# A change to a kernel

A Trainium2 kernel in Tile. Each change is traced through the code before it is run; then its result is given, and at the end why.

## The inputs

From the reference program:

~~~python
kernel_name = 'mk_recurrent_d1_jaxref_r8_94d95e'
~~~

The reference program's inputs, by name, type and shape:

~~~text
L0_attn_x: float32 [4, 512, 256]
L0_attn_Wq: float32 [256, 2048]
L0_attn_Wk: float32 [256, 512]
L0_attn_Wv: float32 [256, 512]
L0_attn_Wo: float32 [2048, 256]
L0_ffn_gate_w: float32 [16, 256]
L0_ffn_w_gate_up: float32 [16, 256, 352]
L0_ffn_w_down: float32 [16, 176, 256]
L0_ffn_shared_gate_up: float32 [256, 704]
L0_ffn_shared_down: float32 [352, 256]
~~~

## The kernel

This version passes the check below.

~~~python
import math
from collections import defaultdict
from contextlib import ExitStack
from functools import partial
import concourse.bass as bass
import concourse.tile as tile
from concourse import mybir
from concourse.bass import ts
from concourse.masks import make_identity
from concourse._compat import with_exitstack
F32 = mybir.dt.float32
U32 = mybir.dt.uint32
I32 = mybir.dt.int32
AF = mybir.ActivationFunctionType
ALU = mybir.AluOpType
AX = mybir.AxisListType
PSUM = bass.MemoryType.PSUM
P = 128
THETA = 10000.0
SCALE_BASE = 64
NEG = -1.0e30
HIGHEST = 3.0e38
@with_exitstack
def kernel_body(
    ctx: ExitStack,
    tc: tile.TileContext,
    x: bass.AP,
    w_q: bass.AP,
    w_k: bass.AP,
    w_v: bass.AP,
    w_o: bass.AP,
    gate_w: bass.AP,
    w_gate_up: bass.AP,
    w_down: bass.AP,
    sh_gate_up: bass.AP,
    sh_down: bass.AP,
    rope: bass.AP,
    out: bass.AP,
):
    nc = tc.nc
    ET = mybir.EngineType
    B, S, D = x.shape
    HD = rope.shape[1]
    NH = w_q.shape[1] // HD
    NKV = w_k.shape[1] // HD
    GRP = NH // NKV
    E = gate_w.shape[0]
    I = w_down.shape[1]
    SI = sh_down.shape[0]
    K = 2
    assert HD == P and S % P == 0 and S <= 512 and D % P == 0
    NC = D // P
    NQ = S // P
    NT = B * NQ
    HQ = NQ // 2
    SCALE = 1.0 / math.sqrt(HD)
    NB = NT * K + E - 1
    NB0 = NT * K + E // 2
    IB = P // 2
    IA = I - IB
    assert IA <= P <= I and P == 2 * IB
    NS = -(-SI // P)
    SC = -(-SI // NS)
    xf = x.flatten_outer_dims().rearrange("(n p) d -> p n d", p=P)
    of = out.flatten_outer_dims().rearrange("(n p) d -> p n d", p=P)
    xs_d = tc.dram_tile([NB * P, D], F32, name="xs_d")
    ys_d = tc.dram_tile([NB * P, D], F32, name="ys_d")
    s_d = tc.dram_tile([(B - 1) * S, D], F32, name="s_d")
    sf_d = s_d.rearrange("(n p) d -> p n d", p=P)
    VH, EH = NKV * HD // 2, E // 2
    VW = VH + EH
    v_d = tc.dram_tile([(B - 1) * S, 2 * VW], F32, name="v_d")
    pt_d = [tc.dram_tile([P, NQ * (NQ + 1) // 2 * P], F32, name=f"pt_d{k}") for k in range(2)]
    vf_d = v_d.rearrange("(n p) (h v) -> p n h v", p=P, h=2)
    const = ctx.enter_context(tc.tile_pool(name="const", bufs=1))
    keep = ctx.enter_context(tc.tile_pool(name="keep", bufs=1))
    small = ctx.enter_context(tc.tile_pool(name="small", bufs=3))
    wat = ctx.enter_context(tc.tile_pool(name="wat", bufs=1))
    w2 = ctx.enter_context(tc.tile_pool(name="w2", bufs=2))
    ps_pr = ctx.enter_context(tc.tile_pool(name="ps_pr", bufs=2, space=PSUM))
    ps_sc = ctx.enter_context(tc.tile_pool(name="ps_sc", bufs=2, space=PSUM))
    ps_tr = ctx.enter_context(tc.tile_pool(name="ps_tr", bufs=2, space=PSUM))
    ps_o = ctx.enter_context(tc.tile_pool(name="ps_o", bufs=1, space=PSUM))
    ps_s = ctx.enter_context(tc.tile_pool(name="ps_s", bufs=1, space=PSUM))
    xn = keep.tile([P, NT, D], F32, name="xn")
    xnT = keep.tile([P, NC, NT * P], F32, name="xnT")
    s_sb = keep.tile([P, NQ, D], F32, name="s_sb")
    mv = keep.tile([P, NQ, 2], F32, name="mv")
    rstd = keep.tile([P, NT], F32, name="rstd")
    mean = keep.tile([P, NT], F32, name="mean")
    wts = keep.tile([P, K, NT], F32, name="wts")
    slot = keep.tile([P, K, NT], U32, name="slot")
    blk = keep.tile([1, NB + 1], I32, name="blk")
    hT_all = [keep.tile([P, 2, P], F32, name=f"hT{k}") for k in range(2)]
    wk = wat.tile([P, NC, NKV * HD], F32, name="wk")
    wq = wat.tile([P, NC, NH * HD], F32, name="wq")
    wo = wat.tile([P, NH, D], F32, name="wo")
    rp = wat.tile([P, 4, S], F32, name="rp")
    sgu = wat.tile([P, NC, 2 * SI], F32, name="sgu")
    sd = wat.tile([P, NS, D], F32, name="sd")
    rt_stack, fe_stack = ExitStack(), ExitStack()
    rt = rt_stack.enter_context(tc.tile_pool(name="rt", bufs=1))
    gw = rt.tile([E, D], F32, name="gw")
    wv = rt.tile([P, NC, 2, VW], F32, name="wv")
    def load_wq(q, engine=nc.sync):
        return engine.dma_start(
            wq[:, :, ts(q, GRP * HD)],
            w_q[:, ts(q, GRP * HD)].rearrange("(c p) n -> p c n", p=P),
        )
    def behind(first, *loads):
        for i in loads:
            tc.add_manual_dep(
                i.ins, first.ins.name,
                mybir.DependencyInfo(
                    mybir.DependencyClass.Sync, mybir.DependencyReason.SCHED_ONLY
                ),
                reason="pace",
            )
    for n in range(NQ):
        (nc.sync, nc.scalar)[n % 2].dma_start(xn[:, n, :], xf[:, n, :])
    nc.sync.dma_start(wk, w_k.rearrange("(c p) n -> p c n", p=P))
    load_wq(0)
    nc.sync.dma_start(rp[:, 2:], rope[2:].rearrange("k p s -> p k s"))
    nc.sync.dma_start(gw, gate_w)
    for k in range(2):
        nc.sync.dma_start(
            wv[:, :, k, :VH], w_v[:, ts(k, VH)].rearrange("(c p) n -> p c n", p=P)
        )
    nc.sync.dma_start(rp[:, :2], rope[:2].rearrange("k p s -> p k s"))
    nc.sync.dma_start(sgu, sh_gate_up.rearrange("(c p) j -> p c j", p=P))
    load_wq(1)
    for b in range(1, B):
        nc.sync.dma_start(xn[:, ts(b, NQ), :], xf[:, ts(b, NQ), :])
    def zeros(a, lo, hi):
        return nc.gpsimd.dma_start(
            a[lo * P : hi * P, :].rearrange("(b p) d -> p b d", p=P),
            zero.unsqueeze(1).to_broadcast([P, hi - lo, D]),
        )
    def load_wo(q):
        return nc.gpsimd.dma_start(
            wo[:, ts(q, GRP), :],
            w_o[ts(q, GRP * HD), :].rearrange("(h p) n -> p h n", p=P),
        )
    def load_last():
        for c in range(NS):
            m = min(SC, SI - c * SC)
            nc.gpsimd.dma_start(sd[:m, c, :], sh_down[c * SC : c * SC + m, :])
        return zeros(ys_d, NB0, NB)
    zero = const.tile([P, D], F32, name="zero")
    nc.gpsimd.memset(zero, 0.0)
    ident = const.tile([P, P], F32, name="ident")
    make_identity(nc, ident)
    mask = wat.tile([P, S], F32, name="mask")
    nc.gpsimd.memset(mask, 0.0)
    nc.gpsimd.affine_select(
        out=mask, in_=mask, compare_op=ALU.is_ge, fill=NEG,
        base=S - P, pattern=[[-1, S]], channel_multiplier=1,
    )
    QU = P // GRP
    mask4 = wat.tile([P, S], F32, name="mask4")
    nc.gpsimd.memset(mask4, 0.0)
    nc.gpsimd.affine_select(
        out=mask4[:QU], in_=mask4[:QU], compare_op=ALU.is_ge, fill=NEG,
        base=S - QU, pattern=[[-1, S]], channel_multiplier=1,
    )
    for h in range(1, GRP):
        nc.gpsimd.tensor_copy(mask4[ts(h, QU), S - QU :], mask4[:QU, S - QU :])
    eps_t = const.tile([P, 1], F32, name="eps_t")
    nc.gpsimd.memset(eps_t, 1e-5)
    for hT in hT_all:
        nc.gpsimd.memset(hT[:IB, 1, :], 0.0)
    iota_e = rt.tile([P, E], F32, name="iota_e")
    nc.gpsimd.iota(
        iota_e, pattern=[[1, E]], base=0, channel_multiplier=0,
        allow_small_or_imprecise_dtypes=True,
    )
    before = rt.tile([P, P], F32, name="before")
    nc.gpsimd.memset(before, 1.0)
    nc.gpsimd.affine_select(
        out=before, in_=before, compare_op=ALU.is_gt, fill=0.0,
        base=0, pattern=[[1, P]], channel_multiplier=-1,
    )
    ones = rt.tile([P, P], F32, name="ones")
    nc.gpsimd.memset(ones, 1.0)
    steps = rt.tile([P, NT], F32, name="steps")
    nc.gpsimd.iota(
        steps, pattern=[[P, NT]], base=0, channel_multiplier=0,
        allow_small_or_imprecise_dtypes=True,
    )
    iota_b = rt.tile([1, NB], F32, name="iota_b")
    nc.gpsimd.iota(
        iota_b, pattern=[[1, NB]], base=0, channel_multiplier=0,
        allow_small_or_imprecise_dtypes=True,
    )
    def norm_first():
        r = rstd[:, :NQ]
        nc.scalar.activation(r[:, 0:1], eps_t, AF.Sqrt)
        for n in range(NQ):
            st = small.tile([P, nc.vector.BN_STATS_DIM], F32, name="st")
            nc.vector.bn_stats(st, xn[:, n, :])
            nc.vector.bn_aggr(mv[:, n, :], st)
            if n % HQ == HQ - 1:
                h = slice(n + 1 - HQ, n + 1)
                nc.scalar.activation(r[:, h], mv[:, h, 1], AF.Sqrt, bias=eps_t)
        for n in range(NQ):
            if n % HQ == 0:
                nc.vector.reciprocal(r[:, n : n + HQ], r[:, n : n + HQ])
            nc.vector.tensor_scalar(
                xn[:, n, :], xn[:, n, :], mv[:, n, 0:1], rstd[:, n : n + 1],
                ALU.subtract, ALU.mult,
            )
    def stats_of(n):
        for f, a in ((AF.Copy, mean), (AF.Square, rstd)):
            junk = rt.tile([P, D], F32, name="junk")
            kw = dict(scale=-1.0 / D) if f == AF.Copy else dict(bias=mean[:, n : n + 1])
            nc.scalar.activation(junk, xn[:, n, :], f, accum_out=a[:, n : n + 1], **kw)
    def halved(a, t, w, total):
        while w > 1:
            w //= 2
            o = t[:, :, :w] if w > 1 else total.unsqueeze(2)
            nc.gpsimd.tensor_add(o, a[:, :, :w], a[:, :, w : 2 * w])
            a = t
    def stats_of_last():
        b = B - 1
        x, m = xn[:, ts(b, NQ), :], mean[:, ts(b, NQ)]
        t = rt.tile([P, NQ, D // 2], F32, name="halves")
        d = rt.tile([P, NQ, D], F32, name="differences")
        halved(x, t, D, m)
        nc.gpsimd.tensor_scalar_mul(m, m, -1.0 / D)
        for n in range(NQ):
            nc.gpsimd.tensor_scalar_add(d[:, n, :], x[:, n, :], m[:, n : n + 1])
        nc.gpsimd.tensor_mul(d, d, d)
        halved(d, t, D, rstd[:, ts(b, NQ)])
    def deviations():
        r = rstd[:, NQ:]
        nc.scalar.activation(r, r, AF.Sqrt, bias=eps_t, scale=1.0 / D)
    def norms():
        r, m = rstd[:, NQ:], mean[:, NQ:]
        nc.vector.reciprocal(r, r)
        nc.gpsimd.tensor_mul(m, m, r)
        for n in range(NQ, NT):
            nc.gpsimd.tensor_scalar(
                xn[:, n, :], xn[:, n, :], rstd[:, n : n + 1], mean[:, n : n + 1],
                ALU.mult, ALU.add,
            )
    def turn(b, c):
        tp = ps_tr.tile([P, S], F32, name="tp")
        for t in range(NQ):
            nc.tensor.transpose(tp[:, ts(t, P)], xn[:, b * NQ + t, ts(c, P)], ident)
        nc.scalar.copy(xnT[:, c, ts(b, S)], tp)
    def turn_first():
        tps = [ps_tr.tile([P, S], F32, name="tp") for _ in range(NC)]
        for t in range(NQ):
            for c in range(NC):
                nc.tensor.transpose(tps[c][:, ts(t, P)], xn[:, t, ts(c, P)], ident)
        for c in range(NC):
            copy = (nc.scalar.copy, nc.vector.tensor_copy)[c % 2]
            paced.append(copy(xnT[:, c, :S], tps[c]))
    upto = rt.tile([P, E, E], F32, name="upto")
    nc.gpsimd.memset(upto, 1.0)
    nc.gpsimd.affine_select(
        out=upto, in_=upto, compare_op=ALU.is_ge, fill=0.0,
        base=0, pattern=[[1, E], [-1, E]], channel_multiplier=0,
    )
    full = [P, NT, E]
    lg = rt.tile(full, F32, name="r_lg")
    top = rt.tile([P, NT], F32, name="r_top")
    tot = rt.tile([P, NT], F32, name="r_tot")
    m8 = rt.tile([P, NT, 8], F32, name="r_m8")
    i8 = rt.tile([P, NT, 8], U32, name="r_i8")
    idx = rt.tile([P, NT, 8], F32, name="r_idx")
    pick = [rt.tile(full, F32, name=f"r_p{k}") for k in range(K)]
    both = rt.tile(full, F32, name="junk")
    run = rt.tile(full, F32, name="r_run")
    pos = rt.tile(full, F32, name="r_pos")
    def router_weights():
        tp = ps_tr.tile([P, S], F32, name="tp")
        for c in range(NC):
            nc.tensor.transpose(tp[:, ts(c, E)], gw[:, ts(c, P)], ident[:E, :E])
        nc.scalar.copy(
            wv[:, :, :, VH:], tp[:, : NC * E].rearrange("p (c h e) -> p c h e", c=NC, h=2)
        )
    def route_exp(b):
        r, shape = ts(b, NQ), [P, NQ, E]
        nc.vector.tensor_reduce(top[:, r], lg[:, r, :], AX.X, ALU.max)
        nc.vector.tensor_tensor(
            lg[:, r, :], lg[:, r, :], top[:, r].unsqueeze(2).to_broadcast(shape), ALU.subtract
        )
        nc.scalar.activation(lg[:, r, :], lg[:, r, :], AF.Exp)
    def route_top(b, h):
        r, shape = ts(b, NQ), [P, NQ, E]
        if h == 0:
            nc.vector.tensor_reduce(tot[:, r], lg[:, r, :], AX.X, ALU.add)
            nc.vector.reciprocal(tot[:, r], tot[:, r])
            nc.vector.tensor_tensor(
                lg[:, r, :], lg[:, r, :], tot[:, r].unsqueeze(2).to_broadcast(shape), ALU.mult
            )
        for n in range(b * NQ + h * HQ, b * NQ + (h + 1) * HQ):
            nc.vector.max(m8[:, n, :], lg[:, n, :])
            nc.vector.max_index(i8[:, n, :], m8[:, n, :], lg[:, n, :])
    def route_pick(b):
        r, shape = ts(b, NQ), [P, NQ, E]
        nc.vector.tensor_copy(idx[:, r, :], i8[:, r, :])
        ie = iota_e.unsqueeze(1).to_broadcast(shape)
        for k in range(K):
            nc.vector.tensor_copy(wts[:, k, r], m8[:, r, k])
            nc.vector.tensor_tensor(
                pick[k][:, r, :], ie, idx[:, r, k : k + 1].to_broadcast(shape), ALU.is_equal
            )
        nc.vector.tensor_add(both[:, r, :], pick[0][:, r, :], pick[1][:, r, :])
        for n in range(b * NQ, (b + 1) * NQ):
            if n:
                nc.vector.tensor_add(run[:, n, :], run[:, n - 1, :], both[:, n, :])
            else:
                nc.vector.tensor_copy(run[:, n, :], both[:, n, :])
    def route_slots():
        nc.gpsimd.tensor_sub(pos, run, both)
        cn = ps_tr.tile([P, 2, E], F32, name="tp")
        nc.tensor.matmul(cn[:, 0, :], before, run[:, NT - 1, :], start=True, stop=True)
        nc.tensor.matmul(cn[:, 1, :], ones, run[:, NT - 1, :], start=True, stop=True)
        cnt = rt.tile([P, 2, E], F32, name="r_cnt")
        nc.scalar.copy(cnt, cn)
        yield
        sq = [P, E, NT]
        cmp = rt.tile(sq, F32, name="gw")
        nc.vector.tensor_tensor(
            cmp, cnt[:, 1, :].unsqueeze(2).to_broadcast(sq),
            steps.unsqueeze(1).to_broadcast(sq), ALU.is_gt,
        )
        nb = rt.tile([P, E], F32, name="r_nb")
        nc.vector.tensor_reduce(nb, cmp, AX.X, ALU.add)
        yield
        cum = rt.tile([P, E, E], F32, name="halves")
        nc.vector.tensor_tensor(
            cum, nb.unsqueeze(1).to_broadcast([P, E, E]), upto, ALU.mult
        )
        end = rt.tile([P, E], F32, name="r_end")
        nc.vector.tensor_reduce(end, cum, AX.X, ALU.add)
        yield
        base = rt.tile([P, E], F32, name="r_base")
        nc.vector.tensor_sub(base, end, nb)
        nc.vector.scalar_tensor_tensor(
            base, base, float(P), cnt[:, 0, :], ALU.mult, ALU.add
        )
        nc.gpsimd.tensor_tensor(pos, pos, base.unsqueeze(1).to_broadcast(full), ALU.add)
        for k in range(K):
            nc.gpsimd.tensor_mul(pick[k], pick[k], pos)
        yield
        sf = rt.tile([P, K, NT], F32, name="r_sf")
        for k in range(K):
            nc.vector.tensor_reduce(sf[:, k, :], pick[k], AX.X, ALU.add)
        nc.vector.tensor_copy(slot, sf)
        yield
        wide = [1, NB, E]
        le = rt.tile(wide, F32, name="differences")
        nc.vector.tensor_tensor(
            le, iota_b.unsqueeze(2).to_broadcast(wide),
            end[0:1, :].unsqueeze(1).to_broadcast(wide), ALU.is_ge,
        )
        yield
        ex = rt.tile([1, NB], F32, name="r_ex")
        nc.vector.tensor_reduce(ex, le, AX.X, ALU.add)
        nc.vector.tensor_scalar_min(ex, ex, float(E - 1))
        nc.vector.tensor_copy(blk[:, :NB], ex)
        nc.vector.tensor_copy(blk[:, NB:], end[0:1, E - 1 :])
    scattered, paced = [], []
    def scatter(n):
        for k in range(K):
            i = nc.gpsimd.indirect_dma_start(
                out=xs_d,
                out_offset=bass.IndirectOffsetOnAxis(ap=slot[:, k, n : n + 1], axis=0),
                in_=xn[:, n, :], in_offset=None,
            )
            behind(paced[-1], i)
            for j in scattered:
                tc.declare_no_dep(i.ins, j.ins, reason="no two pairs have the same slot")
            scattered.append(i)
    wg_t, wd_t, xsT_t, hT_t = {}, {}, {}, {}
    wd_rows = bass.AP(w_down.tensor, w_down.offset, [[I * D, E], [D, P], [(I - P) * D, 2], [1, D]])
    def silu_times(h, g, u):
        nc.scalar.activation(h, g, AF.Tanh, scale=0.5)
        nc.vector.scalar_tensor_tensor(h, h, 1.0, g, ALU.add, ALU.mult)
        nc.vector.scalar_tensor_tensor(h, h, 0.5, u, ALU.mult, ALU.mult)
    def block_xs(i, n):
        xs = fe.tile([P, 2, D], F32, name="xs", bufs=1)
        nc.sync.dma_start(xs[:, :n, :], xs_d[i * P : (i + n) * P, :].rearrange("(n p) d -> p n d", p=P))
        for k in range(n):
            xsT_t[i + k] = xs[:, k, :]
    def block_load(i, copy=nc.gpsimd.tensor_copy):
        e = nc.sync.value_load(blk[0:1, i : i + 1], min_val=0, max_val=E - 1)
        wg = fe.tile([P, NC, 2, I], F32, name="wg", bufs=3)
        nc.sync.dma_start(
            wg.rearrange("p c t j -> p (c t j)"),
            w_gate_up[bass.ds(e, 1)].rearrange("o (p c) j -> p (o c j)", c=NC),
        )
        wb = fe.tile([P, NC, 2 * IB], F32, name="wb", bufs=2)
        copy(
            wb.rearrange("p c (t j) -> p (c t) j", t=2),
            wg.rearrange("p c t j -> p (c t) j")[:, :, IA:],
        )
        wg_t[i] = wg, wb
        wd_t[i] = fe.tile([P, 2, D], F32, name="wd", bufs=4)
        nc.sync.dma_start(wd_t[i], wd_rows[bass.ds(e, 1)].rearrange("o p c d -> p (o c) d"))
    def block_tokens(i, n):
        tp = ps_tr.tile([P, S], F32, name="tp")
        xsT = fe.tile([P, 2, NC, P], F32, name="xsT")
        for k in range(n):
            xs = xsT_t[i + k]
            for c in range(NC):
                nc.tensor.transpose(tp[:, ts(k * NC + c, P)], xs[:, c::NC], ident)
            xsT_t[i + k] = xsT[:, k]
        nc.scalar.copy(
            xsT[:, :n].rearrange("p n c t -> p (n c t)"), tp[:, : n * NC * P]
        )
    def block_hidden(i, pool, name):
        xsT, (wg, wb) = xsT_t.pop(i), wg_t.pop(i)
        gu = pool.tile([P, 3, P], F32, name=name)
        for k, m in enumerate((IA, IA, P)):
            for c in range(NC):
                w = wg[:, c, k, :IA] if k < 2 else wb[:, c, :]
                nc.tensor.matmul(
                    gu[:m, k, :], w, xsT[:, c, :], start=(c == 0), stop=(c == NC - 1)
                )
        hT = hT_all[i % 2]
        silu_times(hT[:IA, 0, :], gu[:IA, 0, :], gu[:IA, 1, :])
        silu_times(hT[IB:, 1, :], gu[:IB, 2, :], gu[IB:, 2, :])
        hT_t[i] = hT
    def spare(i):
        if i % 2:
            return ps_s.tile([P, D], F32, name="s")
        return ps_tr.tile([P, D], F32, name="tp")
    ys_t = []
    def block_down(i, n):
        hT, wd = hT_t.pop(i), wd_t.pop(i)
        y = ps_tr.tile([P, D], F32, name="tp")
        for c, m in enumerate((IA, P)):
            nc.tensor.matmul(y, hT[:m, c, :], wd[:m, c, :], start=(c == 0), stop=(c == 1))
        if not ys_t:
            ys_t.append([fe.tile([P, 2, D], F32, name="ys", bufs=1), 0])
        ys, k = ys_t[0]
        nc.scalar.copy(ys[:, k, :], y)
        ys_t[0][1] = k + 1
        if k == n - 1:
            ys_t.pop()
            lo = i + 1 - n
            nc.sync.dma_start(
                ys_d[lo * P : (i + 1) * P, :].rearrange("(n p) d -> p n d", p=P),
                ys[:, :n, :],
            )
    def more_blocks():
        n = nc.values_load(
            blk[0:1, NB : NB + 1], engines=[ET.PE, ET.DVE, ET.Activation, ET.SP],
            min_val=0, max_val=NB,
        )
        with tc.If(n > NB0, label="more"):
            for i in range(NB0, NB):
                block_xs(i, 1)
                block_load(i, nc.scalar.copy)
                block_tokens(i, 1)
                block_hidden(i, *PR)
                block_down(i, 1)
    hsT_t = {}
    def shared_hidden(b, c):
        if c == 0:
            hsT_t[b] = w2.tile([P, NS, S], F32, name="hsT", bufs=1)
        m = min(SC, SI - c * SC)
        g, u = [ps_tr.tile([P, S], F32, name="tp") for _ in range(2)]
        for o, ps in ((0, g), (SI, u)):
            for d in range(NC):
                nc.tensor.matmul(
                    ps[:m], sgu[:, d, o + c * SC : o + c * SC + m], xnT[:, d, ts(b, S)],
                    start=(d == 0), stop=(d == NC - 1),
                )
        silu_times(hsT_t[b][:m, c, :], g[:m], u[:m])
    def shared_down(b, t):
        y = spare(t)
        for c in range(NS):
            m = min(SC, SI - c * SC)
            nc.tensor.matmul(
                y, hsT_t[b][:m, c, ts(t, P)], sd[:m, c, :],
                start=(c == 0), stop=(c == NS - 1),
            )
        nc.scalar.copy(xn[:, b * NQ + t, :], y)
    yk_t = {}
    def gather(n):
        for k in range(K):
            yk_t[n, k] = f2.tile([P, D], F32, name="yk", bufs=6)
            nc.gpsimd.indirect_dma_start(
                out=yk_t[n, k], out_offset=None, in_=ys_d,
                in_offset=bass.IndirectOffsetOnAxis(ap=slot[:, k, n : n + 1], axis=0),
            )
    def combine(n):
        for k in range(K):
            nc.vector.scalar_tensor_tensor(
                xn[:, n, :], yk_t.pop((n, k)), wts[:, k, n : n + 1], xn[:, n, :],
                ALU.mult, ALU.add,
            )
    gth_t, xr_t, sr_t = {}, {}, {}
    def half(b, h):
        return slice(b * NQ + h * HQ, b * NQ + (h + 1) * HQ)
    def gate_tanh(b, h):
        gth_t[b, h] = f2.tile([P, HQ, D], F32, name="gth", bufs=1)
        nc.scalar.activation(gth_t[b, h], xn[:, half(b, h), :], AF.Tanh, scale=0.5)
    def gate(b, h):
        g, t = xn[:, half(b, h), :], gth_t.pop((b, h))
        if b < B - 1:
            nc.gpsimd.tensor_scalar(t, t, 0.5, 0.5, ALU.mult, ALU.add)
            nc.gpsimd.tensor_mul(g, g, t)
        else:
            nc.vector.scalar_tensor_tensor(g, t, 1.0, g, ALU.add, ALU.mult)
    def reload(b, h):
        xr_t[b, h] = f2.tile([P, HQ, D], F32, name="xr", bufs=3)
        nc.gpsimd.dma_start(xr_t[b, h], xf[:, half(b, h), :])
        if b < B - 1:
            sr_t[b, h] = f2.tile([P, HQ, D], F32, name="sr", bufs=2)
            nc.gpsimd.dma_start(sr_t[b, h], sf_d[:, half(b, h), :])
    def finish(b, h):
        g = xn[:, half(b, h), :]
        nc.gpsimd.tensor_mul(g, g, sr_t.pop((b, h)))
        nc.gpsimd.tensor_add(g, g, xr_t.pop((b, h)))
        nc.gpsimd.dma_start(of[:, half(b, h), :], g)
    def finish_last(h):
        g, s = xn[:, half(B - 1, h), :], s_sb[:, ts(h, HQ), :]
        nc.vector.scalar_tensor_tensor(s, g, 0.5, s, ALU.mult, ALU.mult)
        nc.vector.tensor_add(s, s, xr_t.pop((B - 1, h)))
    G = B * NH
    PO, PS, TP, PR = (ps_o, "po"), (ps_s, "s"), (ps_tr, "tp"), (ps_pr, "pr")
    v_sb, kT, qT, prob, sums_t, oT = {}, {}, {}, {}, {}, {}
    AHEAD = 2
    def keys(g):
        return (g + AHEAD) % GRP == 0 and g + AHEAD < G
    def plain(g):
        return not keys(g) and (12 <= g < S1_0 + 1 or E1 + 2 * NS <= g < GT + 2)
    def value(b, t, *banks):
        n = b * NQ + t
        if b:
            v = rt.tile([P, 2, VW], F32, name="v_st", bufs=2)
        else:
            if t == 0:
                v_sb[b] = w2.tile([P, NQ, 2, VW], F32, name="v_sb", bufs=1)
            v = v_sb[b][:, t]
        for k, (pool, name) in enumerate(banks):
            pv = pool.tile([P, VW], F32, name=name)
            for c in range(NC):
                nc.tensor.matmul(
                    pv, xnT[:, c, ts(n, P)], wv[:, c, k, :], start=(c == 0), stop=(c == NC - 1)
                )
            nc.scalar.copy(v[:, k, :], pv)
        nc.gpsimd.tensor_copy(lg[:, n, :].rearrange("p (h e) -> p h e", h=2), v[:, :, VH:])
        if b:
            nc.gpsimd.dma_start(vf_d[:, n - NQ], v)
    def reload_values(b):
        pool = w2 if b < B - 1 else f2
        v_sb[b] = pool.tile([P, NQ, 2, VW], F32, name="v_sb", bufs=1)
        for t in range(NQ):
            nc.sync.dma_start(v_sb[b][:, t], vf_d[:, (b - 1) * NQ + t])
    def rotated(b, w, h, cs, sn, out):
        pr = ps_pr.tile([P, S], F32, name="pr")
        for c in range(NC):
            nc.tensor.matmul(
                pr, w[:, c, ts(h, HD)], xnT[:, c, ts(b, S)],
                start=(c == 0), stop=(c == NC - 1),
            )
            if c == NC - 1:
                hh = HD // 2
                t2 = w2.tile([P, S], F32, name="rot2")
                nc.scalar.copy(t2[:hh], pr[hh:])
                nc.scalar.copy(t2[hh:], pr[:hh])
            yield
        nc.vector.tensor_mul(t2, t2, rp[:, sn, :])
        yield
        nc.vector.tensor_mul(pr, pr, rp[:, cs, :])
        yield
        if len(out.shape) > 2:
            pr, t2 = [t.rearrange("p (b q) -> p b q", q=QU) for t in (pr, t2)]
        nc.vector.tensor_add(out, pr, t2)
        yield
    def project(g):
        b, h = divmod(g, NH)
        if h % GRP == 0:
            kT[b, h // GRP] = w2.tile([P, S], F32, name="kT")
            yield from rotated(b, wk, h // GRP, 2, 3, kT[b, h // GRP])
            qT[g // GRP] = w2.tile([P, GRP * S], F32, name="qT")
        j, q = g % GRP, qT[g // GRP]
        if g < G - GRP:
            q = q.rearrange("p (b h q) -> p b h q", h=GRP, q=QU)[:, :, j, :]
        else:
            q = q[:, ts(j, S)]
        yield from rotated(b, wq, h, 0, 1, q)
    off = [P * i * (i + 1) // 2 for i in range(NQ + 1)]
    GT = G - 3
    def slots_of(i):
        last = NQ - 1
        return [(range(i + 1), i, NQ - 1)] if i < last else [
            (range(last), last, NQ - 1), (range(last, NQ), 2 * NQ - 1, 1)
        ]
    place = {(j, i): a + k * d for i in range(NQ) for js, a, d in slots_of(i) for k, j in enumerate(js)}
    assert sorted(place.values()) == list(range(NQ * (NQ + 1) // 2))
    NP = len(place)
    QB = P // 32
    prob_t = [w2.tile([P, off[NQ]], F32, name=f"prob{k}", bufs=1) for k in range(2)]
    def no_probabilities():
        for pb in prob_t:
            behind(paced[-1], nc.gpsimd.memset(pb, 0.0))
    def width(g, i):
        return i * P + (g % GRP + 1) * QU if g < G - GRP else (i + 1) * P
    def score(g, i):
        b, h = divmod(g, NH)
        q, k = divmod(g, GRP)
        if i == 0:
            pb = prob_t[g % 2]
            if g == G - 1:
                pb = w2.tile([P, off[NQ]], F32, name="turned", bufs=2)
            elif GRP <= g < G - GRP and k < 2:
                for j in range(1, NQ + 1):
                    lo = off[j] - P + (k + 1) * QU
                    nc.gpsimd.memset(pb[:, lo : lo + 2 * QU], 0.0)
            mx = small.tile([P, NQ], F32, name="mx")
            prob[g] = (pb, mx)
        pb, mx = prob[g]
        w = width(g, i)
        pool, name = ps_sc, "sc"
        if plain(g + 2):
            pool, name = (TP, (ps_sc, "sc"), (ps_sc, "sc"), PR)[i]
        elif i == 0 and g < GT:
            pool, name = TP if plain(g + 1) else PO
        elif i == NQ - 1 and g < GT and not E0 < g + 2 < E1:
            pool, name = PS
        sc = pool.tile([P, S], F32, name=name)
        nc.tensor.matmul(
            sc[:, :w], qT[q][:, ts(i * GRP + k if g < G - GRP else k * NQ + i, P)],
            kT[b, h // GRP][:, :w], start=True, stop=True,
        )
        nc.vector.tensor_tensor_reduce(
            pb[:, off[i] : off[i] + w], sc[:, :w], (mask4 if g < G - GRP else mask)[:, S - w :],
            -SCALE, HIGHEST, ALU.add, ALU.min, mx[:, i : i + 1],
        )
    def exponents(g, i):
        pb, mx = prob[g]
        if i == 0:
            sums_t[g] = small.tile([P, NQ], F32, name="sums")
        pi = pb[:, off[i] : off[i] + width(g, i)]
        nc.scalar.activation(
            pi, pi, AF.Exp, bias=mx[:, i : i + 1], scale=-1.0,
            accum_out=sums_t[g][:, i : i + 1],
        )
    def inverted(g):
        pb, sums = prob[g][0], sums_t.pop(g)
        ri = small.tile([P, NQ], F32, name="ri")
        nc.vector.reciprocal(ri, sums)
        prob[g] = (pb, ri)
    def normalise(g, i):
        if g >= GT and i == 0:
            inverted(g)
        pb, ri = prob[g]
        pi = pb[:, off[i] : off[i] + width(g, i)]
        if g < GT or i == NQ - 1:
            nc.scalar.activation(pi, pi, AF.Copy, scale=ri[:, i : i + 1])
        else:
            nc.vector.tensor_scalar_mul(pi, pi, ri[:, i : i + 1])
    pT_t = {}
    def transposed(g, i):
        if i == 0:
            pT_t[g] = w2.tile([P, NP, P], F32, name="pT", bufs=2)
        pb = prob[g][0]
        tp = ps_tr.tile([P, S], F32, name="tp")
        for j in range(i + 1):
            nc.tensor.transpose(
                tp[:, ts(j, P)], pb[:, off[i] + j * P : off[i] + (j + 1) * P], ident
            )
        for js, a, d in slots_of(i):
            nc.scalar.copy(
                pT_t[g][:, a : a + d * (len(js) - 1) + 1 : d, :],
                tp[:, js[0] * P : (js[-1] + 1) * P].rearrange("p (j q) -> p j q", q=P),
            )
    bT_t = {}
    def turned(g, i):
        if g not in bT_t:
            bT_t[g] = w2.tile([P, QB, NP, 32], F32, name="turned", bufs=2)
        pb = prob[g][0]
        for js, a, d in slots_of(i):
            nc.vector.transpose(
                bT_t[g][:, :, a : a + d * (len(js) - 1) + 1 : d, :].rearrange("p m j q -> p j m q"),
                pb[:, off[i] + js[0] * P : off[i] + (js[-1] + 1) * P].rearrange(
                    "p (j m k) -> p j m k", m=QB, k=32
                ),
            )
    def sent(g):
        bT = bT_t.pop(g).rearrange("p m i q -> p m (i q)")
        d = pt_d[g % 2].rearrange("(m k) (a c) -> a k m c", k=32, a=QB)
        for a in range(QB):
            nc.sync.dma_start(d[a], bT[ts(a, 32)])
    def brought(g):
        pT_t[g] = w2.tile([P, QB, NP, 32], F32, name="pT", bufs=2)
        nc.sync.dma_start(pT_t[g].rearrange("p a i q -> p (a i q)"), pt_d[g % 2])
    def weigh(g):
        b, h = divmod(g, NH)
        pT = pT_t.pop(g)
        po = ps_o.tile([P, S], F32, name="po")
        k, lo = divmod(h // GRP * HD, VH)
        for j in range(NQ):
            a = place[j, j]
            n = a + NQ - j
            if g < GT:
                o = po.rearrange("p (a i q) -> p a i q", a=QB, q=32)[:, :, j:, :]
                r = pT[:, :, a:n, :]
            else:
                o, r = po[:, j * P :], pT[:, a:n, :]
            nc.tensor.matmul(
                o, v_sb[b][:, j, k, lo : lo + HD], r, start=(j == 0), stop=(j == NQ - 1)
            )
        q, k = divmod(g, GRP)
        if k == 0:
            oT[q] = w2.tile([P, GRP * S], F32, name="oT")
        if g < G - GRP:
            o = oT[q].rearrange("p (b k q) -> p b k q", k=GRP, q=QU)[:, :, k, :]
            po = po.rearrange("p (b q) -> p b q", q=QU)
        elif g < GT:
            o = oT[q][:, ts(k, S)].rearrange("p (i a q) -> p i a q", a=QB, q=32)
            po = po.rearrange("p (a i q) -> p i a q", a=QB, q=32)
        else:
            o = oT[q][:, ts(k, S)]
        paced.append(nc.scalar.copy(o, po))
    def output(q, t, pool=ps_s, name="s"):
        b, k = divmod(q, NKV)
        last = k == NKV - 1
        s = pool.tile([P, D], F32, name=name)
        for j in range(GRP):
            nc.tensor.matmul(
                s, oT[q][:, ts(j * NQ + t, P)], wo[:, k * GRP + j, :],
                start=(j == 0), stop=(j == GRP - 1),
            )
        a = s_sb[:, t, :]
        if k == 0:
            nc.vector.tensor_copy(a, s)
        else:
            nc.vector.tensor_add(a, a, s)
        if last:
            nc.gpsimd.dma_start(sf_d[:, b * NQ + t, :], a)
    end_t = {}
    def ending(j, t):
        h = NH - GRP + j
        if j == 0:
            pool, name = (PR, (ps_sc, "sc"))[t // HQ]
            end_t[t] = pool.tile([P, D], F32, name=name)
        nc.tensor.matmul(
            end_t[t], oT[G // GRP - 1][:, ts(j * NQ + t, P)], wo[:, h, :],
            start=(j == 0), stop=(j == GRP - 1),
        )
        if j == GRP - 1:
            n = (B - 1) * NQ + t
            o = xn[:, n, :]
            nc.vector.scalar_tensor_tensor(o, o, 0.5, end_t[t], ALU.mult, ALU.mult)
            nc.vector.tensor_add(o, o, s_sb[:, t, :])
            nc.sync.dma_start(of[:, n, :], o)
    def weigh_last():
        g = G - 1
        pT = pT_t.pop(g)
        pos_t = [pool.tile([P, S], F32, name=name) for pool, name in (PO, PS)]
        k, lo = divmod((NKV - 1) * HD, VH)
        o = oT[g // GRP][:, ts(GRP - 1, S)]
        for t in range(NQ + 1):
            if t < NQ:
                po = pos_t[t % 2]
                for j in range(t + 1):
                    nc.tensor.matmul(
                        po[:, ts(t, P)], v_sb[B - 1][:, j, k, lo : lo + HD], pT[:, place[j, t], :],
                        start=(j == 0), stop=(j == t),
                    )
                nc.scalar.copy(o[:, ts(t, P)], po[:, ts(t, P)])
            if t:
                ending(GRP - 1, t - 1)
    START, SCORED, TURNED, PROJECTED, WEIGHED, END = range(6)
    at = defaultdict(list)
    def put(step, place, f, *args):
        at[step, place].append((f, args))
    def fill(step, place):
        for f, args in at.pop((step, place), ()):
            f(*args)
    ROUTED = NH - 1
    S1_0 = ROUTED + NQ
    put(-2, TURNED, router_weights)
    put(-2, PROJECTED, value, 0, 0, PO, PS)
    put(-1, PROJECTED, value, 0, 1, TP, TP)
    put(-1, PROJECTED, value, 0, 2, PO, PS)
    put(1, TURNED, value, 0, 3, TP, TP)
    put(-1, START, no_probabilities)
    put(0, START, stats_of_last)
    for n, g in enumerate((0, 1, 1, 2, 2, 3, 3, 3)):
        put(g, END, stats_of, NQ + n)
    put(4, PROJECTED, norms)
    E0 = ROUTED + 1 + NT // 2
    E1 = E0 + 2 + (NB0 + 1) // 2
    for b in range(1, B):
        for c in range(NC):
            put(4 + b, (PROJECTED, WEIGHED)[c], turn, b, c)
        put(b * NH + 3 if b < B - 1 else E1, WEIGHED, reload_values, b)
    def behind_step(f, *args):
        behind(paced[-1], f(*args))
    NZ = 6
    for i, lo in enumerate(range(0, NB, NZ)):
        put(6 + i, START, behind_step, zeros, xs_d, lo, min(lo + NZ, NB))
    for g, f in (
        (6, partial(load_wo, 0)), (5, partial(load_wq, 2, nc.gpsimd)), (8, partial(load_wo, 1)), (7, partial(load_wq, 3, nc.gpsimd)),
        (10, partial(load_wo, 2)), (12, partial(load_wo, 3)), (14, load_last),
    ):
        put(g, START, behind_step, f)
    for b, g in enumerate((6, 8, 9, 11)):
        put(g, TURNED, route_exp, b)
        put(g + 1, TURNED, route_top, b, 0)
        put(g + 1, TURNED, route_top, b, 1)
        put(g + 2, TURNED, route_pick, b)
    router = route_slots()
    for g, p in (
        (13, END), (14, TURNED), (14, TURNED), (15, TURNED), (16, TURNED), (17, TURNED), (18, TURNED)
    ):
        put(g, p, next, router, None)
    for i, (g, p) in enumerate((
        (6, TURNED), (6, WEIGHED), (6, END), (7, TURNED), (7, WEIGHED), (7, END),
        (8, TURNED), (8, END), (9, TURNED), (9, END), (10, TURNED), (10, END),
    )):
        put(g, p, value, 1 + i // NQ, i % NQ, *((PS, PR) if p == WEIGHED else (TP, TP)))
    for n in range(NT):
        put(ROUTED + 1 + n // 2, TURNED, scatter, n)
    for i in range(NB0):
        g = E0 + 1 + i // 2
        if i % 2 == 0:
            put(g - 1, START, block_xs, i, 2)
            put(g - 1, WEIGHED, block_tokens, i, 2)
        if i % 2 == 0:
            put(g, TURNED, block_hidden, i, *PS)
        put(g + 1, SCORED, block_down, i, 2)
    assert NB0 % 2 == 0
    for i in range(NB0):
        put(E0 + i // 2, TURNED, block_load, i)
    for i in range(1, NB0, 2):
        g = E0 + 1 + i // 2
        put(g, WEIGHED, block_hidden, i, *(TP if keys(g) else PR))
    for b in range(B):
        S0 = (3, S1_0 + 1)[b] if b < B // 2 else E1 + NS * (b - B // 2)
        S1 = S1_0 + b * (NS + 1) if b < B // 2 else S0 + NS
        for c in range(NS):
            put(S0 + c, TURNED if b or c else PROJECTED, shared_hidden, b, c)
        for t in range(NQ):
            put(S1, SCORED, shared_down, b, t)
            g = E1 + 1 + (4 * (b * NQ + t)) // 5
            put(g - 2, END, gather, b * NQ + t)
            put(g, TURNED, combine, b * NQ + t)
            if t % HQ == HQ - 1:
                h = t // HQ
                put(g, WEIGHED, gate_tanh, b, h)
                put(g + 1, TURNED, gate, b, h)
                put(g, END, reload, b, h)
                if b < B - 1:
                    put(g + 2, WEIGHED, finish, b, h)
                else:
                    put(G + 1 + h, WEIGHED, finish_last, h)
    q = (G - 1) // GRP - 1
    two = [(ending, (j, t)) for t in range(NQ) for j in range(2)]
    third = [(ending, (2, t)) for t in range(NQ)]
    tail = [
        [[], [(output, (q, 0))]],
        [[(output, (q, 1))], [(output, (q, 2, *PR))]],
        [[(output, (q, 3))], two],
        [third[:HQ], third[HQ:]],
    ]
    assert len(tail) == GRP == NQ
    put(4, TURNED, deviations)
    with tc.manual_schedule(engines={ET.PE, ET.DVE, ET.Activation, ET.SP}):
        w = ps_sc.tile([P, S], F32, name="sc")
        def busy(n):
            for _ in range(n):
                nc.tensor.matmul(w[:, :D], zero[:, :P], zero, start=True, stop=True)
        busy(6)
        norm_first()
        turn_first()
        busy(1)
        for g in range(-AHEAD, G + GRP):
            a, n, w, q = g - 2, g - 3, g - 4, g - 2 * GRP
            if g == E0 - 1:
                for _ in router:
                    pass
                rt_stack.close()
                fe = fe_stack.enter_context(tc.tile_pool(name="fe", bufs=2))
            fill(g, START)
            pieces = project(g + AHEAD) if g + AHEAD < G else iter(())
            for _ in range(NC):
                next(pieces, None)
            if 0 <= n < GT:
                for i in reversed(range(NQ)):
                    turned(n, i)
                sent(n)
            for i in range(NQ):
                if 0 <= a < G:
                    score(a, i)
                if GT <= n < G:
                    normalise(n, i)
                if GT <= w < G:
                    transposed(w, i)
                if g >= G and i % HQ:
                    for f, args in tail[g - G][i // HQ]:
                        f(*args)
                if i and 0 <= a < G:
                    exponents(a, i - 1)
                if i == HQ - 1:
                    fill(g, SCORED)
            if 0 <= a < G:
                exponents(a, NQ - 1)
            fill(g, TURNED)
            if 0 <= n < GT:
                brought(n)
            for _ in range(3 if keys(g) else 1):
                next(pieces, None)
            if 0 <= a < GT:
                inverted(a)
            for _ in pieces:
                pass
            fill(g, PROJECTED)
            if plain(g) or g == GT + 2:
                output(q // GRP, q % GRP)
                for i in reversed(range(NQ if a < GT else 0)):
                    normalise(a, i)
            if g == E1 - 1:
                tc.mark_branch_hint_location("more", "LikelyTaken", engines=[ET.PE])
            if 0 <= w < G - 1:
                weigh(w)
            elif w == G - 1:
                weigh_last()
            fill(g, WEIGHED)
            if 0 <= a < GT and not plain(g):
                for i in reversed(range(NQ)):
                    normalise(a, i)
            if g == E1 - 1:
                more_blocks()
                fe_stack.close()
                f2 = ctx.enter_context(tc.tile_pool(name="f2", bufs=2))
            if 0 <= q and g < G and not plain(g) and g != GT + 2:
                output(q // GRP, q % GRP)
            fill(g, END)
        assert not at
_INS = [
    "L0_attn_x", "L0_attn_Wq", "L0_attn_Wk", "L0_attn_Wv", "L0_attn_Wo",
    "L0_ffn_gate_w", "L0_ffn_w_gate_up", "L0_ffn_w_down",
    "L0_ffn_shared_gate_up", "L0_ffn_shared_down",
]
def _rope_tables(seq, head_dim):
    import numpy as np
    f = np.float32
    half = head_dim // 2
    inv_freq = f(1.0) / (f(THETA) ** (np.arange(half, dtype=f) / f(half)))
    pos = np.arange(seq, dtype=f)
    freqs = np.outer(pos, inv_freq).astype(f)
    freqs = np.concatenate([freqs, freqs], axis=-1)
    cos, sin = np.cos(freqs), np.sin(freqs)
    sin[:, :half] *= -1
    s = (pos + f(SCALE_BASE / 2.0)) / f(SCALE_BASE)
    s = np.broadcast_to(s[:, None], (seq, half))
    xs = np.stack([s, f(1.0) / s], axis=-1).reshape(seq, head_dim)
    kx = f(1.0) / xs
    tables = np.stack([cos * xs, sin * xs, cos * kx, sin * kx])
    return np.ascontiguousarray(tables.transpose(0, 2, 1)).astype(f)
def kernel(**inputs):
    import numpy as _np
    import concourse.bacc as _bacc
    import concourse.tile as _tile
    from concourse import mybir as _mybir
    from concourse.bass_utils import run_bass_kernel_spmd as _run
    nc = _bacc.Bacc("TRN2", target_bir_lowering=False, num_devices=1)
    arrays, args = {}, []
    def given(name, a):
        arrays[name] = a
        args.append(
            nc.dram_tensor(name, a.shape, _mybir.dt.from_np(a.dtype), kind="ExternalInput").ap()
        )
    for name in _INS:
        given(f"in_{name}_dram", _np.ascontiguousarray(inputs[name]))
    shape = inputs["L0_attn_x"].shape
    given("rope_dram", _rope_tables(shape[1], P))
    args.append(nc.dram_tensor("out_0_dram", shape, F32, kind="ExternalOutput").ap())
    with _tile.TileContext(nc) as tc:
        kernel_body(tc, *args)
    r = _run(nc, [arrays], core_ids=[0])
    return r.results[0]["out_0_dram"]
~~~

## The check

Each version is built for the chip and then run in the instruction-level simulator with its race detector on. The run must end, and the outputs must be finite and agree with the reference within bounds. A version can fail by a data race, a semaphore race, a deadlock, NaN or inf, wrong values, a read of memory that it has not written, or a refusal by the build. The simulator fills memory that was never written with NaN and refuses most reads of bytes that still belong to an earlier tile. Tile gives a tile its slot at its first write; tiles of one tag take their slots in the order in which the code first writes them, while other ready work may be reordered; a deadlock over slots is found when the kernel is built.

## Change 1, to the kernel above

~~~diff
--- before.py
+++ after.py
@@ -809,10 +809,11 @@
         put(g, TURNED, route_exp, b)
         put(g + 1, TURNED, route_top, b, 0)
         put(g + 1, TURNED, route_top, b, 1)
-        put(g + 2, TURNED, route_pick, b)
+        put(g + 2, PROJECTED, route_pick, b)
     router = route_slots()
     for g, p in (
-        (13, END), (14, TURNED), (14, TURNED), (15, TURNED), (16, TURNED), (17, TURNED), (18, TURNED)
+        (13, END), (14, PROJECTED), (14, PROJECTED), (15, PROJECTED), (16, PROJECTED),
+        (17, PROJECTED), (18, PROJECTED)
     ):
         put(g, p, next, router, None)
     for i, (g, p) in enumerate((
@@ -845,11 +846,11 @@
             put(S1, SCORED, shared_down, b, t)
             g = E1 + 1 + (4 * (b * NQ + t)) // 5
             put(g - 2, END, gather, b * NQ + t)
-            put(g, TURNED, combine, b * NQ + t)
+            put(g, PROJECTED, combine, b * NQ + t)
             if t % HQ == HQ - 1:
                 h = t // HQ
                 put(g, WEIGHED, gate_tanh, b, h)
-                put(g + 1, TURNED, gate, b, h)
+                put(g + 1, PROJECTED, gate, b, h)
                 put(g, END, reload, b, h)
                 if b < B - 1:
                     put(g + 2, WEIGHED, finish, b, h)
~~~

### Trace

1. The diff, hunk by hunk:
   - `route_pick` moves from `(g + 2, TURNED)` to `(g + 2, PROJECTED)`. It touches `idx`, `wts`, `pick`, `both` and `run`.
   - Six of the seven `next(router)` calls move from TURNED to PROJECTED at steps 14, 14, 15, 16, 17 and 18. They touch `r_cnt`, `gw`, `r_nb`, `halves`, `r_end`, `r_base`, `pos`, `pick`, `r_sf`, `slot`, `differences`, `r_ex` and `blk`.
   - `combine` moves to PROJECTED of the same step (`yk`, `wts`, `xn`).
   - `gate` moves to PROJECTED of `g + 1` (`gth`, `xn`).
   - No shape, pool, tag or bank changes.

2. Sizes from the printed code. `value` is put for t = 0..3 of batch 0 and for 12 more tiles at `1 + i // NQ, i % NQ`, so NQ = 4, B = 4 and NT = 16. `assert len(tail) == GRP == NQ` gives GRP = 4. `load_wq` and `load_wo` are called for q = 0..3, each covering GRP heads, so NH = 16 and G = 64. Then ROUTED = 15, S1_0 = 19 and E0 = 15 + 1 + 8 = 24.

3. Order within a step: `fill(g, START)`, SCORED, `fill(g, TURNED)`, the remaining pieces, `fill(g, PROJECTED)`, `weigh`, `fill(g, WEIGHED)`, `fill(g, END)`. Each move therefore delays the code past everything else in TURNED of its step. The question for each is which reader sat behind it there.

4. `route_pick`: b = 0..3 have g = 6, 8, 9, 11, so the picks run at 8, 10, 11 and 13, all PROJECTED. Does the router start too early? Its first call is `(13, END)`, after `(13, PROJECTED)`, so `run[:, NT - 1, :]` is complete before `nc.tensor.matmul(cn[:, 0, :], before, run[:, NT - 1, :]...`. The chain `run[:, n - 1, :]` still goes in b order. Inputs `m8` and `i8` come from `route_top` at `g + 1`, one step earlier. Closed.

5. Router calls, counted by `yield`:
   - (13, END): `pos`, `cnt`.
   - (14): `cmp`, `nb`.
   - (14): `cum`, `end`.
   - (15): `base`, `pos`, `pick`.
   - (16): `sf`, then `nc.vector.tensor_copy(slot, sf)`.
   - (17): `le`.
   - (18): `ex`, `blk`.

   Their order among themselves is unchanged. `blk` is first read by `block_load` at E0 = 24, after 18, so that reader is safe.

6. Who reads `slot` first? `put(ROUTED + 1 + n // 2, TURNED, scatter, n)` places scatter(0) and scatter(1) at (16, TURNED), scatter(2) and scatter(3) at (17, TURNED), and the last pair at 23. Before the change the fifth router call was also at (16, TURNED), put into the list before the scatters, so `slot` was written first. Now `slot` is written at (16, PROJECTED), after `fill(16, TURNED)` has already traced scatter(0) and scatter(1).

7. Could something still put the write ahead of those reads? The scatter takes `ap=slot[:, k, n : n + 1]` as its index operand. `slot = keep.tile([P, K, NT], U32, name="slot")` has no memset, and the only write in the printed code is that `tensor_copy`. Dependencies follow the traced order, so the later write becomes a write after the read and must wait for the scatters. The line `behind(paced[-1], i)` orders a scatter only behind an attention copy in `weigh`. The loop `for _ in router: pass` runs at g = 23, later still. Not closed: four indirect DMAs (n = 0, 1; k = 0, 1) take row indices from bytes nobody has written, and the tile does not even have a slot yet, because its first write comes later.

8. The consequence: the memory is NaN-filled. The index read is itself a read of unwritten memory, and as a U32 such a pattern would be a row far outside `xs_d`, which has NB·P rows. Scatters from n = 2 on come after (16, PROJECTED) and are sound.

9. `combine` and `gate`: with base E1 + 1, the `combine` offsets are (4n)//5. `gather` is put at `g - 2` END and `combine` now at `g` PROJECTED, so no `gather` of an END fill moves across a `combine`. `gate_tanh` reads `xn` at (g, WEIGHED), after PROJECTED. For `gth` with bufs=1, the tightest pair is n = 5 (offset 4) and n = 7 (offset 5): the first `gate` runs at offset 5 PROJECTED, the second `gate_tanh` at offset 5 WEIGHED, so the release still comes first. `finish` at `g + 2` WEIGHED follows `gate`, and `finish_last` is at G + 1 + h. `shared_down` writes `xn` earlier, at SCORED. All close.

10. Weighing: the only fault is the read of `slot` by scatter(0) and scatter(1), one place before its first write. It is certain on every schedule, since the traced order sets the dependency. The failure could surface as a build complaint about a tile without a slot, but the printed material does not show such a check. The forecast is a read of never-written memory.

Verdict before the run: it reads memory that it has not written, or goes out of bounds (chance of passing: 3 in 100).

### Result

The version read memory that it had not written, or went out of bounds.

~~~text
RuntimeError: Attempt to read data for sbuf tensor slot_100 (id: 13) accessed memory that's uninitialized
~~~

## Trying a fix

Step 6 found this fault. The `slot_100` of the message is the tile `slot`, uninitialized when scatter(0) and scatter(1) read it at (16, TURNED). Moving every scatter to PROJECTED keeps the change's moves: at step 16 the router call is put first, so it writes `slot` first.

~~~diff
--- before.py
+++ after.py
@@ -823,5 +823,5 @@
         put(g, p, value, 1 + i // NQ, i % NQ, *((PS, PR) if p == WEIGHED else (TP, TP)))
     for n in range(NT):
-        put(ROUTED + 1 + n // 2, TURNED, scatter, n)
+        put(ROUTED + 1 + n // 2, PROJECTED, scatter, n)
     for i in range(NB0):
         g = E0 + 1 + i // 2
~~~

The list at (16, PROJECTED) now holds the router call before both scatters. The last scatters run at (23, PROJECTED), before `block_xs` reads `xs_d` at (24, START), and use only `keep` tiles after `rt_stack.close()`. `shared_down` overwrites batch 0 of `xn` at step 19, after its scatters at 16 and 17. No slot count changes, and `paced[-1]` stays the same. The remaining risk is a second fault hidden in the moved combines or gates, which looks small. Chance of passing: 93 in 100.

The patched version passed the check.

The run confirms that the order of write and read at step 16 was the fault, and that no second one was hidden in the moved combines or gates; the patched version was not run on a chip. The patch cures the fault and keeps every move of the change. It gives up only the earlier place of all the scatters in their steps, those from step 17 on included, though these were sound. Moving only scatter(0) and scatter(1) would also have put the write first at step 16 (not run).

## Why change 1 failed

The rule comes from the code and the message. Tile orders accesses by the traced order, so an index must be written before the indirect DMA that uses it is traced.

In the passing kernel the call that ends with `nc.vector.tensor_copy(slot, sf)` and the first scatters shared one list, at `(16, TURNED)`. The `put` of the call precedes theirs, so the list order protected the read.

A chip would be harmed too (not run): the first two token tiles would go to rows chosen by stale bytes, and their proper rows of `xs_d` would miss them. The debugging page of the Trainium skill lists a DMA at an invalid address as a cause of an abort.

The trace in hindsight. The forecast before the run of change 1 was right. Step 6 decided it, and step 7 closed off a rescue by the scheduler. Recounted: seven router calls over six `yield` lines, picks at 8, 10, 11 and 13, E0 = 24, the last scatters at 23, and four bad DMAs.

Step 7's "does not even have a slot yet" is not shown by any run. Step 9 calls n = 5 and n = 7 the tightest pair for `gth`, but n = 9 (offset 7) and n = 11 (offset 8) are as tight; the same order of `gate` before `gate_tanh` covers them. Step 10's doubt about a build complaint is settled: the program was built and failed on a read in simulation. The patched version keeps the moves of `route_pick`, `combine` and `gate`, and all six router moves, so the conclusions of steps 4, 5 and 9 agree with its pass.

To carry over. When work is moved to a later place in a step-by-step schedule, list every consumer that is traced between the old place and the new one, those queued later in the same list included. A consumer left behind, here an indirect DMA's index read, is traced before its producer, and dependency tracking then orders the write after it.
